# A change to a kernel

A Trainium2 kernel in raw Bass. Each change is traced through the code before it is run; then its result is given, and at the end why.

## The inputs

The reference program's inputs, by name, type and shape:

~~~text
L0_attn_x: float32 [2, 2048, 128]
L0_attn_time_decay: float32 [128]
L0_attn_time_first: float32 [128]
L0_attn_time_shift: float32 [1, 1, 128]
L0_attn_Wk: float32 [128, 128]
L0_attn_Wv: float32 [128, 128]
L0_attn_Wr: float32 [128, 128]
L0_attn_Wck: float32 [512, 128]
L0_attn_Wcv: float32 [128, 512]
L0_attn_Wcr: float32 [128, 128]
L0_attn_ln1_w: float32 [128]
L0_attn_ln1_b: float32 [128]
L0_attn_ln2_w: float32 [128]
L0_attn_ln2_b: float32 [128]
L0_ffn_w1_w: float32 [512, 128]
L0_ffn_w1_s: float32 [512]
L0_ffn_w2_w: float32 [512, 128]
L0_ffn_w2_s: float32 [512]
L0_ffn_h1_w: float32 [512, 512]
L0_ffn_h1_s: float32 [512]
L0_ffn_h2_w: float32 [512, 512]
L0_ffn_h2_s: float32 [512]
L0_ffn_w3_w: float32 [128, 512]
L0_ffn_w3_s: float32 [128]
L1_attn_W_in: float32 [128, 512]
L1_attn_conv_w: float32 [4, 1, 256]
L1_attn_conv_b: float32 [256]
L1_attn_W_x: float32 [256, 96]
L1_attn_W_dt: float32 [64, 256]
L1_attn_b_dt: float32 [256]
L1_attn_A_log: float32 [256, 16]
L1_attn_D: float32 [256]
L1_attn_W_out: float32 [256, 128]
L1_ffn_gate_w: float32 [128, 8]
L1_ffn_gate_b: float32 [8]
L1_ffn_w1: float32 [8, 128, 512]
L1_ffn_w3: float32 [8, 128, 512]
L1_ffn_w2: float32 [8, 512, 128]
~~~

## The kernel

This version passes the check below. Parts that the changes do not touch are left out, as marked.

~~~python
from contextlib import ExitStack, contextmanager
import concourse.bass as bass
from concourse import mybir
F32 = mybir.dt.float32
BF16 = mybir.dt.bfloat16
F16 = mybir.dt.float16
ALU = mybir.AluOpType
ACT = mybir.ActivationFunctionType
AX = mybir.AxisListType
P = 128
B = 2
T = 2048
N = 512
NT = T // N
FFN = 512
FC = FFN // P
INTER = 256
CB = INTER // P
DST = 16
DTR = 64
TAPS = 4
E = 8
# ... lines 23 to 26 left out
for _name, _count in (
    ("time_first", 1), ("time_shift", 1), ("ln1_w", 1), ("ln1_b", 1), ("ln2_w", 1), ("ln2_b", 1),
    ("w1_s", FC), ("w2_s", FC), ("h1_s", FC), ("h2_s", FC), ("w3_s", 1),
    ("conv_w", TAPS * CB), ("conv_b", CB), ("b_dt", CB), ("D", CB), ("A_log", CB * DST), ("gate_b", E),
# ... lines 31 to 33 left out
def build(nc, xT, vecs, att_w, cv_w, tern_w, hid_w, w3_w, ssm_w, dt_w, moe_w13, moe_w2, gate_w, consts, selectors, iota_c, outT,
          last_phase=4):
    ctx = ExitStack()
    with ctx:
        def sb(name, shape, dt=F32, scope=ctx):
            return scope.enter_context(nc.sbuf_tensor(name, shape, dt))
        def sem(name):
            return ctx.enter_context(nc.semaphore(name))
# ... lines 42 to 45 left out
        sel = sb("sel", [3 * 2 * DST, 2 * DST, P], BF16)
        ssmw = sb("ssmw", [P, 2 * INTER + CB * (DTR + 6 * DST) + CB * P])
        win = ssmw[:, 0:2 * INTER]
        wx = ssmw[:, 2 * INTER:2 * INTER + CB * (DTR + 6 * DST)].rearrange("p (c m) -> p c m", c=CB)
        wout = ssmw[:, 2 * INTER + CB * (DTR + 6 * DST):].rearrange("p (c m) -> p c m", c=CB)
# ... lines 51 to 62 left out
        with ExitStack() as mem12:
# ... lines 64 to 73 left out
            G.ones, G.sel, G.attw, G.cvw, G.ternw, G.hidw, G.w3w = (
                ones, sel, attw, cvw, ternw, hidw, w3w)
# ... lines 76 to 93 left out
        G.moe13, G.moe2 = moe13, moe2
# ... lines 95 to 100 left out
def finish(nc, ctx, src, outT):
    done = ctx.enter_context(nc.semaphore("out_done"))
# ... lines 103 to 115 left out
def phase_time_mix(nc, G):
    vec, X, XA, G2, col, ds = G.vec, G.X, G.XA, G.G2, G.col, G.ds
    mem = ExitStack()
    with mem:
        def sb(name, shape, dt=F32):
            return mem.enter_context(nc.sbuf_tensor(name, shape, dt))
# ... lines 122 to 138 left out
        C = [mem.enter_context(nc.psum_tensor(f"pC1_{b}", [P, N], F32)) for b in range(B)]
        V = [mem.enter_context(nc.psum_tensor(f"pV1_{b}", [P, N], F32)) for b in range(B)]
        K = [mem.enter_context(nc.psum_tensor(f"pK1_{b}", [P, N], F32)) for b in range(B)]
        R = [mem.enter_context(nc.psum_tensor(f"pR1_{b}", [P, N], F32)) for b in range(B)]
        names = ("carry_init centred squared variance logs rstd xn ln1 tsg mixed0 mixed projected maxima steps argA argB factors "
                 "sums logsum dist argC argD decays vweight gate bv numer diff blend shift gated added "
                 "centred2 squared2 variance2 log2 rstd2 centre_free carried").split()
        S = mem.enter_context(semaphores_of_phase(nc, "tm_", names))
        block = mem.enter_context(nc.Block())
# ... lines 148 to 150 left out
        def _(sp):
# ... lines 152 to 155 left out
            with sp.Fori(1, NT) as t:
# ... lines 157 to 161 left out
            for dst, src in ((G.ssmw[:, :], G.ssm_w), (G.dtw[:, :], G.dt_w), (G.sel[:, :, :], G.selectors)):
                sp.dma_start(dst, src).then_inc(G.ssm_loaded, 16)
        @block.tensor
        def _(pe):
# ... lines 166 to 175 left out
            def body(t, first):
# ... lines 177 to 185 left out
                for b in range(B):
                    pe.wait_ge(S["mixed"], at(t, b))
                    for w, dst in ((0, K[b]), (1, V[b]), (2, R[b])):
                        last = nc.tensor.matmul(dst[:], G.attw[:, w, :], mix[:, b, :], start=True, stop=True)
                    last.then_inc(S["projected"], 1)
# ... lines 191 to 194 left out
            with pe.Fori(1, NT) as t:
                body(t, False)
            ln2_centre(NT - 1)
            ln2_variance(NT - 1, NT - 1)
        @block.scalar
        def _(act):
# ... lines 201 to 242 left out
            with act.Fori(1, NT) as t:
                body(t, False)
            ln2_square(NT - 1)
            ln2_inverse_root(NT - 1)
        @block.gpsimd
        def _(pool):
            with pool.Fori(0, NT) as t:
# ... lines 250 to 256 left out
        def _(dve):
# ... lines 258 to 267 left out
            for b in range(B):
# ... lines 269 to 271 left out
                last = nc.vector.memset(run[:, b, 3, 0:1], 0.0)
            last.then_inc(S["carry_init"], 1)
# ... lines 274 to 346 left out
            with dve.Fori(1, NT) as t:
                body(t, False)
            ln2_scale(NT - 1)
            dve.wait_ge(S["centre_free"], NT * B + B)
            for b in range(B):
                nc.vector.tensor_copy(G2[:, b, 0:1], G2[:, b, T:T + 1])
def phase_ffn(nc, G):
    vec, X, XA, G2, col, ds = G.vec, G.X, G.XA, G.G2, G.col, G.ds
    mem = ExitStack()
    KS, HS, G1S, G2S = 4.0, 16.0, 64.0, 256.0
    with mem:
        def sb(name, shape, dt=F32):
            return mem.enter_context(nc.sbuf_tensor(name, shape, dt))
# ... lines 360 to 387 left out
        M = [mem.enter_context(nc.psum_tensor(f"pM2_{b}", [P, N], F32)) for b in range(B)]
        Y = [mem.enter_context(nc.psum_tensor(f"pY2_{b}", [P, N], F32)) for b in range(B)]
        R = [mem.enter_context(nc.psum_tensor(f"pR2_{i}", [P, N], F32)) for i in range(4)]
# ... lines 391 to 395 left out
        names = ("scaled_w3 centred_w3 w3_high w3_low scales w_high w_low tsg mixed mix_high mix_low keys relus squares "
# ... lines 397 to 400 left out
                 "down squaredC varianceC logC rstdC scaledC addedC").split()
        S = mem.enter_context(semaphores_of_phase(nc, "ffn_", names))
        block = mem.enter_context(nc.Block())
# ... lines 404 to 408 left out
        def _(pe):
# ... lines 410 to 415 left out
            for f in range(FC):
                last = nc.tensor.matmul(R[0][:, f * P:(f + 1) * P], G.w3w[:, f * P:(f + 1) * P], G.centre,
                                        start=True, stop=True)
            last.then_inc(S["centred_w3"], 1)
# ... lines 420 to 424 left out
            def body(t, first):
# ... lines 426 to 441 left out
                for b in range(B):
                    for f in range(FC):
                        pe.wait_ge(S["keys_low"], nth(t, b, f))
                        last = product(Y[b][:], cv_hi[:, f, :], cv_lo[:, f, :], B_hi[:, b, f, :], B_lo[:, b, f, :],
                                       f == 0, f == FC - 1)
                    last.then_inc(S["values"], 1)
# ... lines 448 to 460 left out
                for b in range(B):
                    pe.wait_ge(S["z_low"], at(t, b))
                    for f in range(FC):
# ... lines 464 to 466 left out
                        for w in range(2):
                            last = product(R[2 * (i % 2) + w][:], tern_hi[:, w, f * P:(f + 1) * P],
                                           tern_lo[:, w, f * P:(f + 1) * P], z_hi[:, b, :], z_lo[:, b, :], True, True)
                        last.then_inc(S["up"], 1)
                pe.wait_ge(S["w_low"], ALL)
                for layer, hi, lo, done, ready in ((0, A_hi, A_lo, S["gelu1"], S["hidden_low"]),
                                                   (1, B_hi, B_lo, S["gelu2"], S["gelu1_low"])):
                    up = (S["up1"], S["up2"])[layer]
                    for b in range(B):
                        for o in range(FC):
# ... lines 477 to 483 left out
                            for k in range(FC):
                                if o == 0:
                                    pe.wait_ge(ready, nth(t, b, k))
                                last = product(R[o][:], hid_hi[:, layer, k, o * P:(o + 1) * P],
                                               hid_lo[:, layer, k, o * P:(o + 1) * P], hi[:, b, k, :], lo[:, b, k, :],
                                               k == 0, k == FC - 1)
                            last.then_inc(up, 1)
                for b in range(B):
                    for k in range(FC):
                        pe.wait_ge(S["gelu2_low"], nth(t, b, k))
                        last = product(M[b][:], w3_hi[:, k * P:(k + 1) * P], w3_lo[:, k * P:(k + 1) * P],
                                       A_hi[:, b, k, :], A_lo[:, b, k, :], k == 0, k == FC - 1)
                    last.then_inc(S["down"], 1)
            body(0, True)
            with pe.Fori(1, NT) as t:
                body(t, False)
            finish_before(NT)
        @block.scalar
        def _(act):
# ... lines 503 to 511 left out
            for i, (w, hi, lo) in enumerate(weights):
                nc.scalar.activation(hi, w, ACT.Copy, scale=WS).then_inc(S["w_high"], 1)
                if i == 0:
                    act.wait_ge(S["centred_w3"], 1)
                    nc.scalar.activation(w3_hi[:, :], R[0][:], ACT.Copy, scale=WS).then_inc(S["w3_high"], 1)
# ... lines 517 to 567 left out
            with act.Fori(1, NT) as t:
                body(t, False)
            square_before(NT)
            finish_before(NT)
        @block.gpsimd
        def _(pool):
# ... lines 574 to 579 left out
            with pool.Fori(0, NT) as t:
# ... lines 581 to 591 left out
        def _(dve):
            dve.wait_ge(G.ffn_loaded, 64)
            nc.vector.tensor_scalar(G.w3w[:, :], G.w3w[:, :], col("w3_s"), None, ALU.mult).then_inc(S["scaled_w3"], 1)
            for name, factor in (("w1_s", 1 / WS), ("w2_s", HS / WS), ("h1_s", 1 / (WS * HS)), ("h2_s", 1 / (WS * G1S))):
                first = VECS[name]
                last = nc.vector.tensor_scalar(vec[:, first:first + FC], vec[:, first:first + FC], factor, None, ALU.mult)
            last.then_inc(S["scales"], 1)
# ... lines 599 to 640 left out
                    b, f = i // FC, i % FC
                    dve.wait_ge(S["relus"], nth(t, b, f))
                    if b:
                        dve.wait_ge(S["keys_low"], nth(t, b - 1, f))
                    elif not first:
                        dve.wait_ge(S["gelu2_low"], nth(t - 1, B - 1, f))
                    nc.vector.tensor_tensor(stage[:, f, :], R[f][:], relu[:, i % 2, :], ALU.mult)\
                      .then_inc(S["squares"], 1)
                    if i:
                        high_part(t, i - 1, S["squares"], B_hi, S["keys_high"])
                    if i == FC and not first:
                        finish_before(t)
                high_part(t, B * FC - 1, S["squares"], B_hi, S["keys_high"])
                for b in range(B):
                    dve.wait_ge(S["values"], at(t, b))
                    dve.wait_ge(S["gate"], at(t, b))
                    nc.vector.scalar_tensor_tensor(out=rc[:, b, :], in0=Y[b][:], scalar=1.0 / (WS * KS),
                                                   in1=rc[:, b, :], op0=ALU.mult, op1=ALU.mult).then_inc(S["gated"], 1)
                for b in range(B):
                    dve.wait_ge(S["gated"], at(t, b))
                    nc.vector.tensor_tensor(z[:, b, :], rc[:, b, :], XA[:, b, ds(t)], ALU.add).then_inc(S["residual"], 1)
                for b in range(B):
                    scale(b, M[b], S["rstdA"], S["scaledA"], at(t, b), scaled[:, b, :])
                for b in range(B):
                    add_residual(t, b, S["scaledA"], S["addedA"], at(t, b))
                for b in range(B):
                    scale(b, M[b], S["rstdB"], S["normedB"], at(t, b), z[:, b, :])
                for b in range(B):
                    dve.wait_ge(S["normedB"], at(t, b))
                    nc.vector.tensor_copy(z_hi[:, b, :], z[:, b, :]).then_inc(S["z_high"], 1)
                for i in range(B * FC):
                    b, f = i // FC, i % FC
                    dve.wait_ge(S["silus"], nth(t, b, f))
                    dve.wait_ge(S["hidden_low"] if b else S["keys_low"], nth(t, b - 1 if b else B - 1, f))
                    nc.vector.scalar_tensor_tensor(out=stage[:, f, :], in0=R[2 * (i % 2) + 1][:],
                                                   scalar=col("w2_s", f), in1=silu[:, i % 2, :],
                                                   op0=ALU.mult, op1=ALU.mult).then_inc(S["hidden"], 1)
                    if i:
                        high_part(t, i - 1, S["hidden"], A_hi, S["hidden_high"])
                high_part(t, B * FC - 1, S["hidden"], A_hi, S["hidden_high"])
                for staged, high, low, hi, lo, factor in (
                        (S["gelu1"], S["gelu1_high"], S["gelu1_low"], B_hi, B_lo, G1S),
                        (S["gelu2"], S["gelu2_high"], S["gelu2_low"], A_hi, A_lo, G2S)):
                    for i in range(B * FC):
                        high_part(t, i, staged, hi, high, factor)
                        low_part(t, i, high, hi, lo, low, factor)
            body(0, True)
            with dve.Fori(1, NT) as t:
                body(t, False)
            finish_before(NT)
def tiles(engine, body):
    for b in range(B):
        body(0, b)
    with engine.Fori(1, NT - 1) as t:
        for b in range(B):
            body(t, b)
    for b in range(B):
        body(NT - 1, b)
def is_first(t, b):
    return isinstance(t, int) and t == 0 and b == 0
def is_last(t, b):
    return isinstance(t, int) and t == NT - 1 and b == B - 1
def before(t, b):
    return (t, b - 1) if b else (t - 1, B - 1)
def after(t, b):
    return (t, b + 1) if b < B - 1 else (t + 1, 0)
def wait_past(engine, semaphore, count):
    if not isinstance(count, int) or count > 0:
        engine.wait_ge(semaphore, count)
def phase_ssm(nc, G):
    vec, X, col, ds = G.vec, G.X, G.col, G.ds
# ... lines 712 to 718 stand in the diff
        negA = sb("negA3", [P, CB, DST])
        wsum = sb("wsum3", [P, CB])
        sq = sb("sq3", [P, B, N])
        lnv = rstd = sq
        xn = sb("xn3", [P, B, N])
        raw = sb("raw3", [P, B, CB, N + TAPS - 1])
        h = sb("h3", [P, B, CB, N])
        sgate = sb("sgate3", [P, B, CB, N])
        ygate = sb("ygate3", [P, CB, N])
        tsb = xn[0:DTR, :, :]
        split = sb("split3", [3 * BC, B, N], BF16)
        mid = sb("mid3", [3 * BC, B, N], BF16)
        rest = sq[0:3 * BC, :, :]
# ... lines 732 to 745 stand in the diff
                 "dt dtu bcastB bcastC dA c_in dBu scan kept prod acc y ygated "
                 "down squaredC varianceC logC rstdC scaledC addedC").split()
        S = mem.enter_context(semaphores_of_phase(nc, "ssm_", names))
        block = mem.enter_context(nc.Block())
        def at(t, b):
            return t * B + (b + 1)
        def chunk(t, b, c, of=CB):
            return t * (B * of) + (b * of + c + 1)
        def state(t, b, n):
            return t * (B * DST) + (b * DST + n + 1)
# ... lines 756 to 764 stand in the diff
        def _(sp):
            for dst, src in ((G.moe13[:, :, :], G.moe_w13), (G.moe2[:, :, :], G.moe_w2), (G.gatew[:, :], G.gate_w)):
                sp.dma_start(dst, src).then_inc(G.moe_loaded, 16)
        @block.tensor
        def _(pe):
            def prep(t, b, step):
                if step == 0:
                    wait_past(pe, S["relu"], chunk(t, b, 0) - 1)
                    wait_past(pe, S["scaledC"], at(t, b) - 3)
                    nc.tensor.matmul(Q[0][:], G.centre, X[:, b, ds(t)], start=True, stop=True)\
                      .then_inc(S["centred"], 1)
                elif step == 1:
                    pe.wait_ge(S["squared"], at(t, b))
                    wait_past(pe, S["logC"], at(t, b) - 3)
                    nc.tensor.matmul(Q[1][:], G.ones, sq[:, b, :], start=True, stop=True).then_inc(S["variance"], 1)
                elif step == 2:
                    pe.wait_ge(S["normed"], at(t, b))
                    for c in range(CB):
                        nc.tensor.matmul(Q[c][:], G.win[:, c * P:(c + 1) * P], xn[:, b, :], start=True, stop=True)\
                          .then_inc(S["projected"], 1)
                elif step == 3:
                    for c in range(CB):
                        pe.wait_ge(S["raw_in"], chunk(t, b, c))
                        nc.tensor.matmul(Q[c][:], G.win[:, (CB + c) * P:(CB + c + 1) * P], xn[:, b, :],
                                         start=True, stop=True).then_inc(S["projected"], 1)
                elif step in (4, 5):
                    pe.wait_ge(S["h"], chunk(t, b, CB - 1))
                    q, lo, hi = ((0, 0, DTR), (1, DTR, DTR + 3 * BC))[step - 4]
                    for c in range(CB):
                        last = nc.tensor.matmul(Q[q][0:hi - lo, :], G.wx[:, c, lo:hi], h[:, b, c, :],
                                                start=c == 0, stop=c == CB - 1)
                    last.then_inc(S["xproj"], 1)
                elif step == 6:
                    pe.wait_ge(S["ts_in"], at(t, b))
                    pe.wait_ge(S["rest1"], at(t, b))
                    for c in range(CB):
                        nc.tensor.matmul(Q[c][:], G.dtw[:, c * P:(c + 1) * P], tsb[:, b, :],
                                         start=True, stop=True).then_inc(S["dt_in"], 1)
            def tail(t, b, step):
                if step == 0:
                    pe.wait_ge(S["relu"], prepared(t, b) * CB)
                    pe.wait_ge(S["ygated"], at(t, b))
                    for c in range(CB):
                        last = nc.tensor.matmul(Q[0][:], G.wout[:, c, :], ygate[:, c, :],
                                                start=c == 0, stop=c == CB - 1)
                    last.then_inc(S["down"], 1)
                elif step == 1:
                    pe.wait_ge(S["squaredC"], at(t, b))
                    nc.tensor.matmul(Q[1][:], G.ones, sq[:, b, :], start=True, stop=True)\
                      .then_inc(S["varianceC"], 1)
            def accumulate(t, b, n):
                pe.wait_ge(S["prod"], state(t, b, n))
                if n == 0:
                    wait_past(pe, S["y"], chunk(t, b, 0) - 1)
                for c in range(CB):
                    last = nc.tensor.matmul(YB[c][:], G.ident, prod[:, slot(b, n), c, :],
                                            start=n == 0, stop=n == DST - 1)
                last.then_inc(S["acc"], 1)
            def body(t, b):
                for n in range(DST):
# ... lines 825 to 835 stand in the diff
                    if not is_first(t, b) and n in PE_TAIL:
                        tail(*before(t, b), PE_TAIL.index(n))
                    if n >= LAG:
                        accumulate(t, b, n - LAG)
                    elif not is_first(t, b):
                        accumulate(*before(t, b), DST - LAG + n)
            PE_PREP, PE_TAIL = (0, 1, 3, 4, 8, 9, 10), (12, 14)
            pe.wait_ge(G.ssm_loaded, 48)
            for step in range(7):
                prep(0, 0, step)
            tiles(pe, body)
            for n in range(DST - LAG, DST):
                accumulate(NT - 1, B - 1, n)
            for step in range(2):
                tail(NT - 1, B - 1, step)
        @block.scalar
        def _(act):
            def inverse_root(variance, log, done, t, b):
                act.wait_ge(variance, at(t, b))
                nc.scalar.activation(lnv[:, b, :], Q[1][:], ACT.Ln, bias=G.eps_c).then_inc(log, 1)
                act.wait_ge(log, at(t, b))
                nc.scalar.activation(rstd[:, b, :], lnv[:, b, :], ACT.Exp, scale=-0.5).then_inc(done, 1)
            def prep(t, b, step):
                if step == 0:
                    act.wait_ge(S["centred"], at(t, b))
                    nc.scalar.activation(sq[:, b, :], Q[0][:], ACT.Square).then_inc(S["squared"], 1)
                elif step == 1:
                    inverse_root(S["variance"], S["logs"], S["rstd"], t, b)
                elif step == 2:
                    for c in range(CB):
                        act.wait_ge(S["projected"], chunk(t, b, c, 2 * CB))
                        wait_past(act, S["carried"], at(t, b) - B)
                        nc.scalar.activation(raw[:, b, c, TAPS - 1:TAPS - 1 + N], Q[c][:], ACT.Copy)\
                          .then_inc(S["raw_in"], 1)
                elif step == 3:
                    for c in range(CB):
                        act.wait_ge(S["raw_in"], chunk(t, b, c))
                        if c == 0:
                            wait_past(act, S["ygated"], at(t, b) - B)
                        nc.scalar.activation(h[:, b, c, :], raw[:, b, c, 0:N], ACT.Identity, scale=col("conv_w", c),
                                             bias=col("conv_b", c)).then_inc(S["tap0"], 1)
                elif step == 4:
                    for c in range(CB):
                        act.wait_ge(S["projected"], chunk(t, b, CB + c, 2 * CB))
                        nc.scalar.activation(sgate[:, b, c, :], Q[c][:], ACT.Silu).then_inc(S["gates"], 1)
                    for c in range(CB):
                        act.wait_ge(S["conv"], chunk(t, b, (TAPS - 2) * CB + c, (TAPS - 1) * CB))
                        nc.scalar.activation(h[:, b, c, :], h[:, b, c, :], ACT.Silu).then_inc(S["h"], 1)
                    act.preload_act_table_set("natural_log_exp_and_others")
                elif step == 5:
                    act.wait_ge(S["xproj"], chunk(t, b, 0))
                    nc.scalar.activation(tsb[:, b, :], Q[0][0:DTR, :], ACT.Copy).then_inc(S["ts_in"], 1)
                    act.wait_ge(S["xproj"], chunk(t, b, 1))
                    wait_past(act, S["bcastC"], state(t, b, 0) - 1 - DST)
                    nc.scalar.activation(split[:, b, :], Q[1][0:3 * BC, :], ACT.Copy).then_inc(S["split1"], 1)
                elif step == 6:
                    for c in range(CB):
                        act.wait_ge(S["dt_in"], chunk(t, b, c))
                        wait_past(act, S["dBu"], state(t, b, 0) - 1 - DST)
                        nc.scalar.activation(dtu[:, b, c, :], Q[c][:], ACT.Abs, bias=col("b_dt", c))\
                          .then_inc(S["magnitude"], 1)
                        nc.scalar.activation(dt[:, b, c, :], Q[c][:], ACT.Relu, bias=col("b_dt", c))\
                          .then_inc(S["relu"], 1)
                elif step == 7:
                    act.wait_ge(S["magnitude"], chunk(t, b, CB - 1))
                    nc.scalar.activation(dtu[:, b, :, :], dtu[:, b, :, :], ACT.Exp, scale=-1.0).then_inc(S["expm"], 1)
                elif step == 8:
                    act.wait_ge(S["expm"], at(t, b))
                    nc.scalar.activation(dtu[:, b, :, :], dtu[:, b, :, :], ACT.Ln, bias=1.0).then_inc(S["log1p"], 1)
            def tail(t, b, step):
                if step == 0:
                    act.wait_ge(S["split4"], prepared(t, b))
                    act.wait_ge(S["down"], at(t, b))
                    nc.scalar.activation(sq[:, b, :], Q[0][:], ACT.Square).then_inc(S["squaredC"], 1)
                elif step == 1:
                    inverse_root(S["varianceC"], S["logC"], S["rstdC"], t, b)
            def body(t, b):
                for n in range(DST):
                    if n == 0:
                        act.wait_ge(S["dt"], at(t, b))
                    wait_past(act, S["scan"], slot_before(t, b, n))
                    for c in range(CB):
                        last = nc.scalar.activation(dA[:, slot(b, n), c, :], dt[:, b, c, :], ACT.Exp,
                                                    scale=negA[:, c, n:n + 1])
# ... lines 920 to 926 stand in the diff
                        tail(*before(t, b), ACT_TAIL.index(n))
            ACT_PREP, ACT_TAIL = (0, 1, 3, 4, 7, 9, 10, 11, 12), (13, 14)
            act.preload_act_table_set("natural_log_exp_and_others")
            nc.scalar.activation(negA[:, :, :].rearrange("p c n -> p (c n)"),
                                 vec[:, VECS["A_log"]:VECS["A_log"] + CB * DST], ACT.Exp).then_inc(S["logA"], 1)
            act.wait_ge(S["carry0"], 3)
            for step in range(9):
                prep(0, 0, step)
            tiles(act, body)
            for step in range(2):
                tail(NT - 1, B - 1, step)
        @block.gpsimd
        def _(pool):
            def prep(t, b, step):
                if step == 0:
                    pool.wait_ge(S["log1p"], at(t, b))
                    nc.gpsimd.tensor_tensor(dt[:, b, :, :], dt[:, b, :, :], dtu[:, b, :, :], ALU.add)\
                      .then_inc(S["dt"], 1)
                elif step == 1:
                    pool.wait_ge(S["dt"], at(t, b))
                    nc.gpsimd.tensor_tensor(dtu[:, b, :, :], dt[:, b, :, :], h[:, b, :, :], ALU.mult)\
                      .then_inc(S["dtu"], 1)
            def tail(t, b, step):
                if step == 0:
                    pool.wait_ge(S["y"], chunk(t, b, CB - 1))
                    wait_past(pool, S["down"], at(t, b) - 1)
                    nc.gpsimd.tensor_tensor(ygate[:, :, :], h[:, b, :, :], sgate[:, b, :, :], ALU.mult)\
                      .then_inc(S["ygated"], 1)
                elif step == 1:
# ... lines 956 to 969 stand in the diff
                        tail(*before(t, b), (2, 15).index(n))
            for step in range(2):
                prep(0, 0, step)
            tiles(pool, body)
            for step in range(2):
                tail(NT - 1, B - 1, step)
        @block.vector
        def _(dve):
            def prep(t, b, step):
                if step == 0:
                    dve.wait_ge(S["rstd"], at(t, b))
                    wait_past(dve, S["addedC"], at(t, b) - 2 * B)
                    nc.vector.tensor_tensor(xn[:, b, :], Q[0][:], rstd[:, b, :], ALU.mult).then_inc(S["normed"], 1)
                elif step <= 3:
                    for c in range(CB):
                        if step == 1:
                            dve.wait_ge(S["tap0"], chunk(t, b, c))
                        else:
                            dve.wait_ge(S["conv"], chunk(t, b, (step - 2) * CB + c, (TAPS - 1) * CB))
                        nc.vector.scalar_tensor_tensor(out=h[:, b, c, :], in0=raw[:, b, c, step:step + N],
                                                       scalar=col("conv_w", step * CB + c), in1=h[:, b, c, :],
                                                       op0=ALU.mult, op1=ALU.add).then_inc(S["conv"], 1)
                elif step == 4:
                    dve.wait_ge(S["conv"], chunk(t, b, (TAPS - 1) * CB - 1, (TAPS - 1) * CB))
                    nc.vector.tensor_copy(raw[:, b, :, 0:TAPS - 1], raw[:, b, :, N:N + TAPS - 1])\
                      .then_inc(S["carried"], 1)
                elif step == 5:
                    dve.wait_ge(S["split1"], at(t, b))
                    nc.vector.tensor_tensor(rest[:, b, :], Q[1][0:3 * BC, :], split[:, b, :], ALU.subtract)\
                      .then_inc(S["rest1"], 1)
                elif step == 6:
                    dve.wait_ge(S["rest1"], at(t, b))
                    nc.vector.tensor_copy(mid[:, b, :], rest[:, b, :]).then_inc(S["split2"], 1)
                elif step == 7:
                    dve.wait_ge(S["split2"], at(t, b))
                    nc.vector.tensor_copy(split[BC:2 * BC, b, :], mid[BC:2 * BC, b, :]).then_inc(S["split3"], 1)
                    nc.vector.tensor_tensor(split[2 * BC:3 * BC, b, :], rest[2 * BC:3 * BC, b, :],
                                            mid[2 * BC:3 * BC, b, :], ALU.subtract).then_inc(S["split4"], 1)
            def tail(t, b, step):
                if step == 0:
                    dve.wait_ge(S["acc"], state(t, b, DST - 1))
                    for c in range(CB):
                        nc.vector.scalar_tensor_tensor(out=h[:, b, c, :], in0=h[:, b, c, :], scalar=col("D", c),
                                                       in1=YB[c][:], op0=ALU.mult, op1=ALU.add).then_inc(S["y"], 1)
                elif step == 1:
                    dve.wait_ge(S["rstdC"], at(t, b))
                    nc.vector.tensor_tensor(xn[:, b, :], Q[0][:], rstd[:, b, :], ALU.mult).then_inc(S["scaledC"], 1)
            def scan(t, b, n):
                dve.wait_ge(S["dBu"], state(t, b, n))
                dve.wait_ge(S["dA"], state(t, b, n))
                wait_past(dve, S["prod"], slot_before(t, b, n))
# ... lines 1021 to 1049 stand in the diff
                        prep(*after(t, b), DVE_PREP.index(n))
            DVE_PREP, DVE_TAIL = (2, 4, 5, 6, 7, 9, 10, 11), (3, 15)
            nc.vector.memset(carry[:], 0.0).then_inc(S["carry0"], 1)
            nc.vector.memset(raw[:, :, :, 0:TAPS - 1], 0.0).then_inc(S["carry0"], 1)
            dve.wait_ge(S["logA"], 1)
            nc.vector.tensor_scalar(negA[:, :, :], negA[:, :, :], -1.0, None, ALU.mult).then_inc(S["carry0"], 1)
            dve.wait_ge(S["carry0"], 3)
            dve.wait_ge(G.ssm_loaded, 48)
            nc.vector.tensor_reduce(wsum[:, :], G.wout, AX.X, ALU.add).then_inc(S["wsum"], 1)
            dve.wait_ge(S["wsum"], 1)
            nc.vector.tensor_scalar(wsum[:, :], wsum[:, :], 1.0 / P, None, ALU.mult).then_inc(S["wmean"], 1)
            dve.wait_ge(S["wmean"], 1)
            for c in range(CB):
                last = nc.vector.tensor_scalar(G.wout[:, c, :], G.wout[:, c, :], wsum[:, c:c + 1], None, ALU.subtract)
            last.then_inc(S["wcentred"], 1)
# ... lines 1065 to 1073 stand in the diff
    vec, X, ds = G.vec, G.X, G.ds
    mem = ExitStack()
    TC = N // P
    U = E * FC
    RING = 4
    LAG = 3
    with mem:
        def sb(name, shape, dt=F32):
            return mem.enter_context(nc.sbuf_tensor(name, shape, dt))
        wmean = sb("wmean4", [P, U])
        iota = sb("iota4", [P, E])
        sq = sb("sq4", [P, B, N])
        lnv = sb("lnv4", [P, B, N])
        rstd = sb("rstd4", [P, B, N])
        xn = sb("xn4", [P, B, N])
        turn = sb("turn4", [P, 1])
        logits = sb("logits4", [P, B, TC, E])
        best = sb("best4", [P, B, TC, E])
        where = sb("where4", [P, B, TC, E], mybir.dt.uint32)
        wheref = sb("wheref4", [P, B, TC, 2])
        gap = sb("gap4", [P, B, TC])
        half = sb("half4", [P, B, TC])
        share = sb("share4", [P, B, TC, 2])
        pick = sb("pick4", [P, B, 2, TC, E])
        comb = sb("comb4", [P, B, TC, E])
        comb_hi = sb("comb_hi4", [P, B, TC, E], F16)
        comb_lo = sb("comb_lo4", [P, B, TC, E], F16)
        ident16 = sb("ident16_4", [P, P], F16)
        xs = sb("xs4", [P, 2, N])
        silu = sb("silu4", [P, 2, N])
        hid = sb("hid4", [P, RING, N])
        xn_hi = sb("xn_hi4", [P, B, N], F16)
        xn_lo = sb("xn_lo4", [P, B, N], F16)
        xs_hi = sb("xs_hi4", [P, 2, N], F16)
        xs_lo = sb("xs_lo4", [P, 2, N], F16)
        hid_hi = sb("hid_hi4", [P, RING, N], F16)
        hid_lo = sb("hid_lo4", [P, RING, N], F16)
        w13_hi = sb("w13_hi4", [P, E, 2 * FFN], F16)
        w13_lo = sb("w13_lo4", [P, E, 2 * FFN], F16)
        w2_hi = sb("w2_hi4", [P, U, P], F16)
        w2_lo = sb("w2_lo4", [P, U, P], F16)
        MS = mem.enter_context(nc.psum_tensor("pSpread4", [P, N], F32))
        MP = mem.enter_context(nc.psum_tensor("pPrep4", [P, N], F32))
        Y = [mem.enter_context(nc.psum_tensor(f"pY4_{b}", [P, N], F32)) for b in range(B)]
        R = [mem.enter_context(nc.psum_tensor(f"pR4_{i}", [P, N], F32)) for i in range(4)]
        names = ("iota wsum wmean wcentred w13_high w13_low w2_high w2_low "
                 "centred squared variance logs rstd normed xn_high xn_low scores logits best gap where wheref "
                 "tanh share1 share2 picks comb comb_high comb_low ident16 spread scaled_x xs_high xs_low "
                 "up silus hidden hid_high hid_low down "
                 "squaredC varianceC logC rstdC scaledC addedC stored").split()
        S = mem.enter_context(semaphores_of_phase(nc, "moe_", names))
        block = mem.enter_context(nc.Block())
        def at(t, b):
            return t * B + (b + 1)
        def unit(t, b, i):
            return t * (B * U) + (b * U + i + 1)
        def expert(t, b, e):
            return t * (B * E) + (b * E + e + 1)
        @block.sync
        def _(sp):
            sp.dma_start(iota[:, :], G.iota_c).then_inc(S["iota"], 16)
            with sp.Fori(0, NT) as t:
                for b in range(B):
                    sp.wait_ge(S["addedC"], at(t, b))
                    sp.dma_start(G.outT[:, b, ds(t)], X[:, b, ds(t)]).then_inc(S["stored"], 16)
            sp.wait_ge(S["stored"], NT * B * 16)
        @block.tensor
        def _(pe):
            def product(out, w_hi, w_lo, x_hi, x_lo, start, stop):
                nc.tensor.matmul(out, w_hi, x_hi, start=start, stop=False)
                nc.tensor.matmul(out, w_hi, x_lo, start=False, stop=False)
                return nc.tensor.matmul(out, w_lo, x_hi, start=False, stop=stop)
            def prep(t, b, step):
# ... lines 1147 to 1153 left out
                elif step == 2:
                    pe.wait_ge(S["normed"], at(t, b))
                    for j in range(TC):
                        last = nc.tensor.matmul(MP[:, j * E:(j + 1) * E], xn[:, b, j * P:(j + 1) * P], G.gatew[:, :],
                                                start=True, stop=True)
                    last.then_inc(S["scores"], 1)
# ... lines 1160 to 1163 left out
            def spread(t, b, e):
# ... lines 1165 to 1167 left out
                for j in range(TC):
                    for part in (comb_hi, comb_lo):
                        last = nc.tensor.matmul(MS[:, j * P:(j + 1) * P],
                                                part[:, b, j, e:e + 1].to_broadcast([P, P]), ident16[:, :],
                                                start=part is comb_hi, stop=part is comb_lo)
                last.then_inc(S["spread"], 1)
            def down(t, b, i):
                pe.wait_ge(S["hid_low"], unit(t, b, i))
                product(Y[b][:], w2_hi[:, i, :], w2_lo[:, i, :], hid_hi[:, i % RING, :], hid_lo[:, i % RING, :],
                        i == 0, i == U - 1).then_inc(S["down"], 1)
            def body(t, b):
                for i in range(U):
                    e, f = divmod(i, FC)
                    if i == 5 and not is_first(t, b):
                        tail(*before(t, b))
# ... lines 1183 to 1200 left out
                    elif not is_first(t, b):
                        down(*before(t, b), U - LAG + i)
# ... lines 1203 to 1210 left out
            for i in range(U - LAG, U):
                down(NT - 1, B - 1, i)
            tail(NT - 1, B - 1)
        @block.scalar
        def _(act):
# ... lines 1216 to 1221 left out
            def prep(t, b, step):
# ... lines 1223 to 1227 left out
                elif step == 2:
                    act.wait_ge(S["normed"], at(t, b))
                    nc.scalar.activation(xn_hi[:, b, :], xn[:, b, :], ACT.Copy).then_inc(S["xn_high"], 1)
# ... lines 1231 to 1239 left out
            def hid_high(t, b, i):
                act.wait_ge(S["hidden"], unit(t, b, i))
                nc.scalar.activation(hid_hi[:, i % RING, :], hid[:, i % RING, :], ACT.Copy).then_inc(S["hid_high"], 1)
            def body(t, b):
                for i in range(U):
# ... lines 1245 to 1249 left out
                    if not is_first(t, b) and i in (3, 6):
                        tail(*before(t, b), (3, 6).index(i))
# ... lines 1252 to 1257 left out
            for e in range(E):
                nc.scalar.activation(w13_hi[:, e, :], G.moe13[:, e, :], ACT.Copy, scale=WS).then_inc(S["w13_high"], 1)
            act.wait_ge(S["wcentred"], 1)
            nc.scalar.activation(w2_hi[:, :, :], G.moe2[:, :, :], ACT.Copy, scale=WS).then_inc(S["w2_high"], 1)
# ... lines 1262 to 1264 left out
            for step in range(2):
                tail(NT - 1, B - 1, step)
        @block.gpsimd
        def _(pool):
# ... lines 1269 to 1272 left out
            def body(t, b):
                for i in range(U):
                    pool.wait_ge(S["hid_high"], unit(t, b, i))
                    nc.gpsimd.tensor_tensor(hid_lo[:, i % RING, :], hid[:, i % RING, :], hid_hi[:, i % RING, :],
# ... lines 1277 to 1282 left out
        def _(dve):
            gate_b = vec[:, VECS["gate_b"]:VECS["gate_b"] + E].unsqueeze(1).to_broadcast([P, TC, E])
            def prep(t, b, step):
# ... lines 1286 to 1293 left out
                elif step == 2:
                    dve.wait_ge(S["logits"], at(t, b))
                    nc.vector.memset(turn[:, :], 0.0)
                    for j in range(TC):
                        last = nc.vector.max(best[:, b, j, :], logits[:, b, j, :])
                    last.then_inc(S["best"], 1)
                elif step == 3:
# ... lines 1301 to 1303 left out
                    for j in range(TC):
                        last = nc.vector.max_index(where[:, b, j, :], best[:, b, j, :], logits[:, b, j, :])
                    last.then_inc(S["where"], 1)
# ... lines 1307 to 1314 left out
                elif step == 5:
# ... lines 1316 to 1318 left out
                    for r in range(2):
                        for j in range(TC):
                            last = nc.vector.tensor_scalar(pick[:, b, r, j, :], iota[:, :], wheref[:, b, j, r:r + 1],
                                                           share[:, b, j, r:r + 1], ALU.is_equal, ALU.mult)
                    last.then_inc(S["picks"], 1)
# ... lines 1324 to 1357 left out
            def body(t, b):
                for i in range(U):
                    e, f = divmod(i, FC)
                    dve.wait_ge(S["silus"], unit(t, b, i))
                    wait_past(dve, S["down"], unit(t, b, i) - RING)
                    nc.vector.scalar_tensor_tensor(out=hid[:, i % RING, :], in0=R[2 * (i % 2) + 1][:],
# ... lines 1364 to 1369 left out
                    if not is_first(t, b) and i in (7, 8):
                        tail(*before(t, b), (7, 8).index(i))
# ... lines 1372 to 1381 left out
            nc.vector.tensor_tensor(G.moe2[:, :, :], G.moe2[:, :, :], wmean[:, :].unsqueeze(2).to_broadcast([P, U, P]),
# ... lines 1383 to 1396 left out
            for step in range(2):
                tail(NT - 1, B - 1, step)
def kernel(**inputs):
# ... lines 1400 to 1408 left out
    vecs = np.concatenate([
# ... lines 1410 to 1415 left out
        rows(a[L1 + "A_log"]).reshape(P, CB * DST), np.broadcast_to(a[F1 + "gate_b"], (P, E)),
# ... lines 1417 to 1419 left out
    selectors = np.zeros((3 * 2 * DST, 2 * DST, P), np.float32)
    for n in range(2 * DST):
        selectors[n::2 * DST, n, :] = 1.0
# ... lines 1423 to 1450 left out
~~~

## The check

Each version is built for the chip and then run in the instruction-level simulator with its race detector on. The run must end, and the outputs must be finite and agree with the reference within bounds. A version can fail by a data race, a semaphore race, a deadlock, NaN or inf, wrong values, a read of memory that it has not written, or a refusal by the build. The simulator fills memory that was never written with NaN and refuses most reads of bytes that still belong to an earlier tile.

## Change 1, to the kernel above

~~~diff
--- before.py
+++ after.py
@@ -712,7 +712,7 @@
     mem = ExitStack()
     BC = 2 * DST
     LAG = 3
-    RING = 3
+    RING = 4
     with mem:
         def sb(name, shape, dt=F32):
             return mem.enter_context(nc.sbuf_tensor(name, shape, dt))
@@ -732,14 +732,13 @@
         dt = sb("dt3", [P, B, CB, N])
         dtu = sb("dtu3", [P, B, CB, N])
         dA = sb("dA3", [P, RING, CB, N])
-        dBu = sb("dBu3", [P, RING, CB, N])
         hs = sb("hs3", [P, RING, CB, N])
         csb = sb("csb3", [P, RING, 1, N])
         prod = sb("prod3", [P, RING, CB, N])
         carry = sb("carry3", [P, B, DST, CB])
         YB = [mem.enter_context(nc.psum_tensor(f"pY3_{c}", [P, N], F32)) for c in range(CB)]
-        BB = [mem.enter_context(nc.psum_tensor(f"pB3_{i}", [P, N], F32)) for i in range(2)]
-        CC = [mem.enter_context(nc.psum_tensor(f"pC3_{i}", [P, N], F32)) for i in range(2)]
+        DD = mem.enter_context(nc.psum_tensor("pD3", [P, 3, N], F32))
+        CC = mem.enter_context(nc.psum_tensor("pC3", [P, N], F32))
         Q = [mem.enter_context(nc.psum_tensor(f"pQ3_{i}", [P, N], F32)) for i in range(2)]
         names = ("logA wsum wmean wcentred carry0 centred squared variance logs rstd normed projected raw_in gates "
                  "tap0 conv carried h xproj ts_in split1 rest1 split2 split3 split4 dt_in magnitude expm log1p relu "
@@ -756,9 +755,11 @@
         def slot(b, n):
             return (b * DST + n) % RING
         def slot_before(t, b, n):
-            place = b * DST + n
-            back = RING if place >= RING else place + 1 + (B * DST - 1 - place) % RING
-            return state(t, b, n) - back
+            return state(t, b, n) - RING
+        def dBu(n):
+            return DD[:, 0:2 + n % 2:1 + n % 2, :]
+        def bcastB(n):
+            return DD[:, 1 + n % 2, :]
         def prepared(t, b):
             return NT * B if isinstance(t, int) and t == NT - 1 else at(t, b) + B
         @block.sync
@@ -825,11 +826,11 @@
                     if n == 0:
                         pe.wait_ge(S["split3"], at(t, b))
                         pe.wait_ge(S["split4"], at(t, b))
-                    wait_past(pe, S["dBu"], state(t, b, n) - 2)
-                    nc.tensor.matmul(BB[n % 2][:], G.sel[:, n, :], split[:, b, :], start=True, stop=True)\
+                    wait_past(pe, S["scan"], state(t, b, n) - 2)
+                    nc.tensor.matmul(bcastB(n), G.sel[:, n, :], split[:, b, :], start=True, stop=True)\
                       .then_inc(S["bcastB"], 1)
-                    wait_past(pe, S["c_in"], state(t, b, n) - 2)
-                    nc.tensor.matmul(CC[n % 2][:], G.sel[:, DST + n, :], split[:, b, :],
+                    wait_past(pe, S["c_in"], state(t, b, n) - 1)
+                    nc.tensor.matmul(CC[:], G.sel[:, DST + n, :], split[:, b, :],
                                      start=True, stop=True).then_inc(S["bcastC"], 1)
                     if not is_last(t, b) and n in PE_PREP:
                         prep(*after(t, b), PE_PREP.index(n))
@@ -920,7 +921,7 @@
                     last.then_inc(S["dA"], 1)
                     act.wait_ge(S["bcastC"], state(t, b, n))
                     wait_past(act, S["prod"], slot_before(t, b, n))
-                    nc.scalar.activation(csb[:, slot(b, n), 0, :], CC[n % 2][:], ACT.Copy).then_inc(S["c_in"], 1)
+                    nc.scalar.activation(csb[:, slot(b, n), 0, :], CC[:], ACT.Copy).then_inc(S["c_in"], 1)
                     if not is_last(t, b) and n in ACT_PREP:
                         prep(*after(t, b), ACT_PREP.index(n))
                     if not is_first(t, b) and n in ACT_TAIL:
@@ -956,14 +957,16 @@
                     pool.wait_ge(S["scaledC"], at(t, b))
                     nc.gpsimd.tensor_tensor(X[:, b, ds(t)], X[:, b, ds(t)], xn[:, b, :], ALU.add)\
                       .then_inc(S["addedC"], 1)
+            def keep(t, b, n):
+                nc.gpsimd.tensor_copy(carry[:, b, n, :], hs[:, slot(b, n), :, N - 1]).then_inc(S["kept"], 1)
             def body(t, b):
                 for n in range(DST):
-                    pool.wait_ge(S["scan"], state(t, b, n))
                     pool.wait_ge(S["c_in"], state(t, b, n))
                     wait_past(pool, S["acc"], slot_before(t, b, n))
                     nc.gpsimd.tensor_tensor(prod[:, slot(b, n), :, :], hs[:, slot(b, n), :, :],
                                             csb[:, slot(b, n), :, :].to_broadcast([P, CB, N]), ALU.mult)\
                       .then_inc(S["prod"], 1)
+                    keep(t, b, n)
                     if not is_last(t, b) and n in (11, 12):
                         prep(*after(t, b), (11, 12).index(n))
                     if not is_first(t, b) and n in (2, 15):
@@ -1021,29 +1024,19 @@
                 wait_past(dve, S["kept"], slot_before(t, b, n))
                 for c in range(CB):
                     last = nc.vector.tensor_tensor_scan(hs[:, slot(b, n), c, :], dA[:, slot(b, n), c, :],
-                                                        dBu[:, slot(b, n), c, :], carry[:, b, n, c:c + 1],
+                                                        dBu(n)[:, c, :], carry[:, b, n, c:c + 1],
                                                         ALU.mult, ALU.add)
                 last.then_inc(S["scan"], 1)
-            def keep(t, b, n):
-                dve.wait_ge(S["scan"], state(t, b, n))
-                nc.vector.tensor_copy(carry[:, b, n, :], hs[:, slot(b, n), :, N - 1]).then_inc(S["kept"], 1)
             def body(t, b):
                 for n in range(DST):
                     if n == 0:
                         dve.wait_ge(S["dtu"], at(t, b))
                     dve.wait_ge(S["bcastB"], state(t, b, n))
-                    wait_past(dve, S["scan"], slot_before(t, b, n))
-                    nc.vector.tensor_tensor(dBu[:, slot(b, n), :, :], dtu[:, b, :, :],
-                                            BB[n % 2][:].unsqueeze(1).to_broadcast([P, CB, N]), ALU.mult)\
+                    wait_past(dve, S["scan"], state(t, b, n) - 1)
+                    nc.vector.tensor_tensor(dBu(n), dtu[:, b, :, :],
+                                            bcastB(n).unsqueeze(1).to_broadcast([P, CB, N]), ALU.mult)\
                       .then_inc(S["dBu"], 1)
-                    if n >= 1:
-                        scan(t, b, n - 1)
-                    elif not is_first(t, b):
-                        scan(*before(t, b), DST - 1)
-                    if n >= 2:
-                        keep(t, b, n - 2)
-                    elif not is_first(t, b):
-                        keep(*before(t, b), DST - 2 + n)
+                    scan(t, b, n)
                     if not is_first(t, b) and n in DVE_TAIL:
                         tail(*before(t, b), DVE_TAIL.index(n))
                     if not is_last(t, b) and n in DVE_PREP:
@@ -1065,9 +1058,6 @@
             for step in range(8):
                 prep(0, 0, step)
             tiles(dve, body)
-            scan(NT - 1, B - 1, DST - 1)
-            for n in range(DST - 2, DST):
-                keep(NT - 1, B - 1, n)
             for step in range(2):
                 tail(NT - 1, B - 1, step)
 def phase_moe(nc, G):
~~~

### Trace

1. The diff in order.
- `RING` goes from 3 to 4. This touches `dA`, `hs`, `csb` and `prod`.
- `dBu3` leaves SBUF. `BB` (two banks) becomes `DD` `[P, 3, N]`, and `CC` shrinks from two banks to one.
- `slot_before` becomes `state - RING`. Helpers `dBu(n)` and `bcastB(n)` index `DD`.
- On PE, the B broadcast waits on `scan` at `state - 2`, and the C broadcast waits on `c_in` at `state - 1`.
- On ACT, `csb` is copied from the single `CC`.
- On Pool, `keep` arrives, the `scan` wait in `body` goes, and `keep` follows each `prod`.
- On DVE, `dBu` goes into PSUM, the scan reads it there, `scan(t, b, n)` follows at once, and DVE's `keep` and the drain loops after `tiles` go.

2. Slots. `slot(b, n) = (b*16 + n) % 4`. A pass over both b values has 32 states, and 32 % 4 = 0, so slots continue evenly into the next t. For b=0, n=0, t=1, the state is 33 and `slot_before` is 29, which is (0, 1, 12): place 28, slot 0. This matches slot 0 of the new state. At t=0, n=0 the value is 1-4=-3 and `wait_past` skips it. The simpler formula is exact for RING 4.

3. PSUM space. `YB` takes 2 banks, `DD` takes 3 x 512 x 4 = 6144 bytes or 3 banks, `CC` takes 1 and `Q` takes 2. The sum is 8, exactly the size. SBUF loses 3*2*512*4 = 12 KiB (`dBu`) and gains 4+4+4 KiB for `dA`, `hs` and `prod` plus 2 KiB for `csb`. The net growth is 2 KiB. The full total cannot be formed from the printed lines.

4. The `DD` views. For even n, `0:2:1` gives banks 0 and 1, and the broadcast is in bank 1. For odd n, `0:3:2` gives banks 0 and 2, and the broadcast is in bank 2. Does the in-place multiply destroy its input? The c=0 half reads bank 1 and writes bank 0. The c=1 half reads bank 1 and writes the same element of bank 1. Each broadcast element is overwritten only at its last use. `dtu` is in SBUF and only one tensor input is in PSUM, which the Trainium skill's page on PSUM permits for VectorE. Output is F32, so the 4-byte write rule is met. The scan takes `dA` from SBUF, `dBu` from PSUM and a pointer scalar, also one PSUM tensor.

5. PE against DVE in `DD`. Matmul n writes bank 1 + n%2 after `wait_past(pe, S["scan"], state(t, b, n) - 2)`. For n=2 the state is 3, so scan >= 1 and scan 0, the last reader of bank 1, is complete. For n=3 scan >= 2 covers bank 2. Across b, state 17 (n=0) waits for 15, which is n=14, the same parity. While DVE handles n in banks 0 and 1, PE may write n+1 in bank 2. No bank is shared.

6. Bank 0 and read-after-write on DVE. `dBu(n)` overwrites bank 0 after `wait_past(dve, S["scan"], state(t, b, n) - 1)`, so scan n-1 has finished reading. `scan` then waits `dBu >= state`, closing the same-engine dependence. Rewriting `dtu` on ACT still waits for `dBu` at `state(t,b,0) - 1 - DST`; for tile (1,0) that is 16, all of tile (0,0).

7. `CC`. PE for n waits `c_in >= state - 1`; at n=1 that is 1, so ACT has drained the bank. ACT for n waits `bcastC >= state`. One bank is safely handed back and forth.

8. Deadlock? PE iteration n needs scan n-2 and c_in n-1. Scan n needs prod and kept n-4. Prod n needs acc n-4, issued by PE in its iteration n-1, since LAG is 3. Each of these requirements points to an earlier item; no cycle is found.

9. Pool's new order. Formerly `pool.wait_ge(S["scan"], state(t, b, n))` stood before `prod`. Now the lines are `pool.wait_ge(S["c_in"], state(t, b, n))`, `wait_past(pool, S["acc"], slot_before(t, b, n))`, then a multiply that reads `hs[:, slot(b, n), :, :]`. The writer of those bytes is DVE's `tensor_tensor_scan`, announced by `S["scan"]`. Does `c_in` carry scan n indirectly?

10. The chain behind `c_in` n. ACT waits `scan` at `slot_before`, that is scan n-4, then `bcastC` n and prod n-4. PE's bcastC n comes after its wait for scan n-2. So `c_in` n never implies scan n. The `acc` wait gives prod n-4, not scan n. `csb` and `dA` are independent of `hs` for the current n, so nothing else adds the edge.

11. The first trip. State is 1. Pool needs c_in >= 1; the acc wait is skipped at -3. ACT does two exps and a copy once `S["dt"]` is 1, with PE's broadcasts depending only on `split3` and `split4`. DVE cannot begin `dBu(0)` until `dtu` is 1, which Pool's prep step 1 raises just before entering the body. DVE then needs a 1024-element multiply and two 512-element scans. Pool, whose `dtu` add-on multiply takes about as long as ACT's three short activations, can find `c_in` met and read slot 0 of `hs` while scan 0 has not written it. No semaphore orders the pair in either direction.

12. A middle trip. At t=1, b=0, n=5 the state is 38. Pool waits c_in >= 38 and acc >= 34, which together guarantee scan >= 36. Scan 38 may be running into slot 1 as Pool reads it. On the last trip, state 128 guarantees only scan 126.

13. `keep` has the same gap. It reads `hs[:, slot(b, n), :, N - 1]` with no wait, right after `prod` on Pool. It also writes `carry[:, b, n, :]`, which scan n reads as its initial value, so that pair is unordered too. The later direction is closed: scan n waits `prod` and `kept` at n-4, and kept n-4 covers the carry of 32 states earlier.

14. Weighing. PSUM reuse, ring arithmetic and progress hold. The removed `scan` wait leaves Pool's reads of `hs` and its write of `carry` unordered with DVE's scan on every state. The fault is structural and present from state 1. Stale or unwritten `hs` values could also give NaN or wrong numbers, but the race detector should meet the unordered pair first. The forecast is a data race.

Verdict before the run: it fails with a data race (chance of passing: 3 in 100).

### Result

The version read memory that it had not written, or went out of bounds.

~~~text
RuntimeError: Attempt to read data for sbuf tensor hs3 (id: 78) accessed memory that's potentially conflicting with
  - B_hi2 (line 359, 
~~~

## Trying a fix

Steps 9 to 11 found this, and step 13 the same gap in `keep`. The message, cut after `B_hi2 (line 359,`, names `hs3`, whose bytes still belong to phase 2's `B_hi2`: Pool read before scan. Pool must wait for scan n before `prod`, which covers `keep` too.

~~~diff
--- before.py
+++ after.py
@@ -962,4 +962,5 @@
             def body(t, b):
                 for n in range(DST):
+                    pool.wait_ge(S["scan"], state(t, b, n))
                     pool.wait_ge(S["c_in"], state(t, b, n))
                     wait_past(pool, S["acc"], slot_before(t, b, n))
~~~

The wait puts both scans of state n before Pool's product, and before `keep` reads `hs` and writes `carry`. Scan n itself needs Pool only up to `prod` and `kept` n-4, so no cycle arises; the Pool tail at n=2 needs `y`, which DVE raises at n=3 after scan 3, and that needs only the previous tile's last product. The remaining risk is a hidden objection to the in-place PSUM multiply or `DD` views. Chance of passing: 88 in 100.

The patched version passed the check.

The run confirms that the restored `scan` wait suffices with the rest of the change kept, the in-place PSUM multiply included; the patched version was not run on a chip. It cures the fault and gives up the unsafe overlap of Pool's product and `keep` with the scan. The forecast's "that needs only the previous tile's last product" is false: scan 3 also waits for `kept` of that state, and for its own `dBu` and `dA`. Its "Scan n itself needs Pool only up to `prod` and `kept` n-4" is too narrow as well: the first `dBu` of a tile also waits for `dtu`, which for a later tile Pool raises after `kept` of n=12 in the tile before. That is still earlier in Pool's order than its wait for the new tile's scan, so no cycle arises.

## Why change 1 failed

The deciding rule is the check's: most reads of bytes that still belong to an earlier tile are refused, this one by Pool among them. Before the change, `pool.wait_ge(S["scan"], state(t, b, n))` protected `prod`, and DVE's own wait protected `keep`. A chip would be harmed too: the Trainium skill's architecture page says the engines run in parallel and synchronize only through semaphores, so Pool could multiply stale data and save a stale carry.

The trace in hindsight. Steps 9 to 13 reach the faulty lines; step 14 picks the wrong symptom. It says "the race detector should meet the unordered pair first", which no step tested. Step 11 had already described the state-1 read as one "while scan 0 has not written it". A conflict needs both accesses, whereas the refusal of foreign bytes needs only the early read. `hs3` lies in this phase's own scope, the message names the phase 2 tensor whose bytes it reuses, and slot 0 has no earlier writer under that name. That pointed to the refused read. Step 10's "nothing else adds the edge" and step 14's "on every state" are also too wide: in each tile after the first, Pool's tail at n=2 waits for `y`, which DVE raises after its scan 3, so Pool's accesses at n=3 come after that scan. The other states have no such wait.

Step 4 spells out only the even case of the in-place multiply. For odd n, c=0 goes from bank 2 to bank 0, and c=1 reads and writes bank 2. The patched version passed with that multiply unchanged, so the omission did not affect the result.

The second gap, in step 13, is `carry` written by `keep` unordered with scan n. The patched version does not have it: the restored wait also precedes `keep` on Pool.

To carry over. When a consumer's wait on its producer is removed, trace what the remaining waits imply at every trip, the first included. If the buffer has no writer yet under its own name, reuses an earlier phase's memory and is read before the producer writes it, expect the refused read before a reported race.
